# A change to a kernel

A Trainium2 kernel in Tile for eight cores. Each change is traced through the code before it is run; then its result is given, and at the end why.

## The reference

~~~python
import numpy as np
import jax
import jax.numpy as jnp
def _softmax(x, axis=-1):
    return jax.nn.softmax(x, axis=axis)
def _gelu(x):
    return jax.nn.gelu(x, approximate=True)
def _silu(x):
    return jax.nn.silu(x)
def _sigmoid(x):
    return jax.nn.sigmoid(x)
def _layernorm(x, axis=-1, eps=1e-05):
    m = jnp.mean(x, axis=axis, keepdims=True)
    v = jnp.var(x, axis=axis, keepdims=True)
    return (x - m) / jnp.sqrt(v + eps)
def _scatter_add(tgt, idx, src, axis=0):
    return tgt.at[idx].add(src)
def _segment_sum(src, seg, n):
    return jax.ops.segment_sum(src, seg, n)
kernel_name = 'mk_flamingo_gated_d1_seqx_r4_9af99c'
def setup_float32(seed: int=0):
    np.random.seed(seed)
    _w = jnp.asarray
    def _rec_inputs():
        import jax
        import jax.numpy as jnp
        _rk = jax.random.key(0)
        x = -0.0003929 + 0.9999 * jax.random.normal(jax.random.fold_in(_rk, 1), (8, 256, 256), jnp.float32)
        _lenS = 256 - jax.random.randint(jax.random.fold_in(_rk, 7), (8,), 0, max(1, 256 // 4) + 1, jnp.int32)
        _lenS2 = 120 - jax.random.randint(jax.random.fold_in(_rk, 8), (8,), 0, max(1, 120 // 4) + 1, jnp.int32)
        _ctx_1024P = jax.random.normal(jax.random.fold_in(_rk, 11), (8, 16, 256), jnp.float32)
        _ctx_1024c = jax.random.dirichlet(jax.random.fold_in(_rk, 511), 0.3 * jnp.ones((16,), jnp.float32), (8, 120))
        _ctx_1024t = jnp.einsum('bsk,bkd->bsd', _ctx_1024c, _ctx_1024P)
        _ctx_1024t = _ctx_1024t * jax.lax.rsqrt(jnp.mean(jnp.square(_ctx_1024t)) + 1e-12) * 0.953939
        ctx_1024 = 2.81802e-05 + 1.00001 * (_ctx_1024t + 0.3 * jax.random.normal(jax.random.fold_in(_rk, 611), (8, 120, 256), jnp.float32))
        _g = jax.random.normal(jax.random.fold_in(_rk, 9001), (2, 1), jnp.float32)
        _g = jnp.sign(_g) * jnp.maximum(jnp.abs(_g), 1.0) + (_g == 0) * 1.0
        g_xattn = _g[0]
        g_ffn = _g[1]
        return (x, ctx_1024, g_xattn, g_ffn)
    x, ctx_1024, g_xattn, g_ffn = _rec_inputs()
    def _L0_xattn_setup():
        import jax, jax.numpy as jnp
        import numpy as np
        QUERY_DIM = 256
        HIDDEN_DIM = 256
        key = jax.random.key(0)
        k1, k2, k3, k4 = jax.random.split(key, 4)
        query = jax.random.normal(k1, (8, 512, QUERY_DIM), dtype=jnp.float32)
        info = jax.random.normal(k2, (8, 512, HIDDEN_DIM), dtype=jnp.float32)
        bound = 1.0 / np.sqrt(QUERY_DIM)
        W = jax.random.uniform(k3, (HIDDEN_DIM, QUERY_DIM), jnp.float32, -bound, bound)
        b = jax.random.uniform(k4, (HIDDEN_DIM,), jnp.float32, -bound, bound)
        return {'query': query, 'info': info, 'W': W, 'b': b}
    _L0_xattn_all = _L0_xattn_setup()
    _L0_xattn_in = {k: v for k, v in _L0_xattn_all.items() if k in ('W', 'b')}
    del _L0_xattn_all
    def _L0_ffn_setup():
        import jax, jax.numpy as jnp
        import numpy as np
        N_HEADS = 4
        key = jax.random.key(0)
        k1, k2, k3, k4 = jax.random.split(key, 4)
        dmodel, n_experts, expert_size = (256, 64, 128)
        B, S = (4, 512)
        x = jax.random.normal(k1, (B, S, dmodel), dtype=jnp.float32)
        expert_sel = jax.random.normal(k2, (n_experts, dmodel), dtype=jnp.float32) * dmodel ** (-0.5)
        keys = jax.random.normal(k3, (n_experts, dmodel, expert_size), dtype=jnp.float32) * dmodel ** (-0.5)
        values = jax.random.normal(k4, (n_experts, expert_size, dmodel), dtype=jnp.float32) * (n_experts * expert_size) ** (-0.5)
        return {'x': x, 'expert_sel': expert_sel, 'keys': keys, 'values': values}
    _L0_ffn_all = _L0_ffn_setup()
    _L0_ffn_in = {k: v for k, v in _L0_ffn_all.items() if k in ('expert_sel', 'keys', 'values')}
    del _L0_ffn_all
    return {'x': x, 'ctx_1024': ctx_1024, 'g_xattn': g_xattn, 'g_ffn': g_ffn, 'L0_xattn_W': _L0_xattn_in['W'], 'L0_xattn_b': _L0_xattn_in['b'], 'L0_ffn_expert_sel': _L0_ffn_in['expert_sel'], 'L0_ffn_keys': _L0_ffn_in['keys'], 'L0_ffn_values': _L0_ffn_in['values']}
def reference_float32(x, ctx_1024, g_xattn, g_ffn, L0_xattn_W, L0_xattn_b, L0_ffn_expert_sel, L0_ffn_keys, L0_ffn_values):
    import jax
    import jax.numpy as jnp
    def _L0_xattn_ref(query, info, W, b):
        import jax, jax.numpy as jnp
        import numpy as np
        QUERY_DIM = 256
        HIDDEN_DIM = 256
        q = jnp.einsum('bsq,hq->bsh', query, W) + b
        scores = jax.nn.softmax(jnp.einsum('bsh,bmh->bsm', q, info), axis=-1)
        return jnp.einsum('bsm,bmh->bsh', scores, info)
    def _L0_ffn_ref(x, expert_sel, keys, values):
        import jax, jax.numpy as jnp
        import numpy as np
        N_HEADS = 4
        B, S, d = x.shape
        n_experts = keys.shape[0]
        xf = x.reshape(-1, d)
        N = xf.shape[0]
        logits = xf @ expert_sel.T
        sel = jax.nn.sigmoid(logits)
        sel_val, sel_idx = jax.lax.top_k(sel, N_HEADS)
        gates = jnp.zeros((N, n_experts), dtype=x.dtype)
        gates = gates.at[jnp.arange(N)[:, None], sel_idx].set(sel_val)
        h = jnp.einsum('nd,kde->nke', xf, keys)
        scores = jax.nn.relu(h) * gates[:, :, None]
        out = jnp.einsum('nke,kev->nv', scores, values)
        return out.reshape(B, S, -1)
    x = x + jnp.tanh(g_xattn[0]) * _L0_xattn_ref(_layernorm(x, axis=-1), ctx_1024, L0_xattn_W, L0_xattn_b)
    x = x + jnp.tanh(g_ffn[0]) * _L0_ffn_ref(_layernorm(x, axis=-1), L0_ffn_expert_sel, L0_ffn_keys, L0_ffn_values)
    return x
_drawn_inputs = setup_float32
def setup_float32(seed=0):
    import zlib
    import numpy as np
    out = dict(_drawn_inputs(seed))
    spreads = {}
    factors = {}
    for name, (base, spread) in spreads.items():
        noise = np.random.default_rng([zlib.crc32(name.encode()), seed]).standard_normal(out[name].shape)
        drawn = base * np.exp(spread * noise) if base else spread * noise
        out[name] = jnp.asarray(drawn.astype(out[name].dtype))
    for name, factor in factors.items():
        out[name] = (out[name] * factor).astype(out[name].dtype)
    return out
def setup_inputs():
    return {k: jnp.asarray(v).astype(jnp.bfloat16) for k, v in setup_float32(0).items()}
def reference(**inputs):
    out = reference_float32(**{k: v.astype(jnp.float32) for k, v in inputs.items()})
    return jax.tree.map(lambda v: v.astype(jnp.bfloat16), out)
~~~

## The kernel

This version passes the check below.

~~~python
from concourse import bass, mybir
from concourse.kernels.custom_comms.operand import get_peer_info
from concourse.libnrt import PhysicalAddress
from concourse.replica_groups import logical_to_physical_core_id
BF = mybir.dt.bfloat16
F32 = mybir.dt.float32
I32 = mybir.dt.int32
ALU = mybir.AluOpType
ACT = mybir.ActivationFunctionType
AX = mybir.AxisListType
ENG = mybir.EngineType
E = 64
C = 16
MC = 120
NS = 16
NSB = 64
T = 2
NB = E // 4
EPS = 1e-5
def input_shard_spec():
    return {
        "x": (("core_a", "core_b", "hbm"), None, None),
        "ctx_1024": (("core_a", "core_b", "hbm"), None, None),
    }
def core_address(logical, node):
    return PhysicalAddress.from_phys(logical_to_physical_core_id(logical, node), node_id=node)
def kernel(tc, ins, outs):
    nc = tc.nc
    x_d, ctx_d = ins["x"], ins["ctx_1024"]
    gx_d, gf_d = ins["g_xattn"], ins["g_ffn"]
    W_d, b_d = ins["L0_xattn_W"], ins["L0_xattn_b"]
    sel_d, keys_d, val_d = ins["L0_ffn_expert_sel"], ins["L0_ffn_keys"], ins["L0_ffn_values"]
    out = outs[0]
    V, A, P, G = nc.vector, nc.scalar, nc.tensor, nc.gpsimd
    with tc.sbuf_pool(name="sb", bufs=1) as sb, tc.psum_pool(name="ps", bufs=6) as ps, tc.psum_pool(name="pacc", bufs=1) as pacc, tc.manual_schedule():
        def st(name, shape, dt=F32):
            return sb.tile(shape, dt, name=name)
        def pt(shape, dt=F32):
            return ps.tile(shape, dt, name="w")
        x = st("x", [128, T, 256], BF)
        cx = st("cx", [MC, 384], BF)
        Wt = st("W", [128, 2, 256], BF)
        sel = st("sel", [E, 256], BF)
        bcol = st("bcol", [128, 2], BF)
        g2 = st("g2", [128, 2], BF)
        keys = st("keys", [128, E, 256], BF)
        vals = st("vals", [128, E, 256], BF)
        A.dma_start(out=x[:], in_=x_d[0].rearrange("(t p) d -> p t d", p=128))
        nc.sync.dma_start(out=Wt[:], in_=W_d.rearrange("(k p) q -> p k q", p=128))
        nc.sync.dma_start(out=cx[:, :256], in_=ctx_d[0])
        nc.sync.dma_start(out=sel[:], in_=sel_d[:, :])
        with nc.allow_non_contiguous_dma(reason="small"):
            nc.sync.dma_start(out=bcol[:], in_=b_d.rearrange("(k p) -> p k", p=128))
            nc.sync.dma_start(out=g2[:, 0:1], in_=gx_d.rearrange("(o i) -> o i", o=1).to_broadcast([128, 1]))
            nc.sync.dma_start(out=g2[:, 1:2], in_=gf_d.rearrange("(o i) -> o i", o=1).to_broadcast([128, 1]))
        EC = 8
        for c in range(E // EC):
            es = slice(c * EC, (c + 1) * EC)
            nc.sync.dma_start(out=keys[:, es], in_=keys_d[es].rearrange("e (p two) f -> p e (two f)", two=2))
        for c in range(E // EC):
            es = slice(c * EC, (c + 1) * EC)
            nc.sync.dma_start(out=vals[:, es], in_=val_d[es].rearrange("e f v -> f e v"))
        ones = st("ones", [128, 128], BF)
        V.memset(ones[:], 1.0)
        mhalf = st("mhalf", [128, T])
        V.memset(mhalf[:], -0.5)
        warm = st("warm", [128, 1])
        V.memset(warm[:], 0.0)
        A.activation(warm[:], warm[:], ACT.Exp)
        ident = st("ident", [128, 128], BF)
        G.affine_select(out=ident[:], in_=ones[:], compare_op=ALU.is_equal, fill=0.0, base=0, pattern=[[-1, 128]], channel_multiplier=1)
        U = st("U", [128, 128], BF)
        G.affine_select(out=U[:], in_=ones[:], compare_op=ALU.is_ge, fill=0.0, base=0, pattern=[[1, 128]], channel_multiplier=-1)
        ioc = st("ioc", [128, C, E], BF)
        G.iota(ioc[:], pattern=[[1, C], [0, E]], base=1, channel_multiplier=0, allow_small_or_imprecise_dtypes=True)
        pi = st("pi", [128, 1], I32)
        G.iota(pi[:], pattern=[[0, 1]], base=0, channel_multiplier=1)
        st1 = st("st1", [128, T, 6])
        mv1 = st("mv1", [128, T, 2])
        r1 = st("r1", [128, T])
        wsum = st("wsum", [128, 2])
        junk = st("junk", [128, 2, 256], BF)
        Wc = st("Wc", [128, 2, 256], BF)
        ctxT = st("ctxT", [128, 2, MC], BF)
        xT = st("xT", [128, 2, T, 128], BF)
        pxT = pt([128, 2, T, 128], BF)
        for t in range(T):
            for k in range(2):
                P.transpose(pxT[:, k, t, :], x[:, t, k * 128:(k + 1) * 128], ident[:])
        pctx = pt([128, 2, MC], BF)
        for k in range(2):
            P.transpose(pctx[:, k, :], cx[:, k * 128:(k + 1) * 128], ident[:MC, :MC])
        V.bn_stats(st1[:, 0, :], x[:, 0, :])
        A.activation(junk[:, 0, :], Wt[:, 0, :], ACT.Copy, scale=-1.0 / 256.0, accum_out=wsum[:, 0:1])
        V.tensor_reduce(wsum[:, 1:2], Wt[:, 1, :], axis=AX.X, op=ALU.add)
        A.copy(xT[:], pxT[:])
        V.bn_stats(st1[:, 1, :], x[:, 1, :])
        V.tensor_scalar(wsum[:, 1:2], wsum[:, 1:2], -1.0 / 256.0, None, ALU.mult)
        A.copy(ctxT[:], pctx[:])
        V.tensor_scalar(Wc[:, 0, :], Wt[:, 0, :], wsum[:, 0:1], None, ALU.add)
        V.tensor_scalar(Wc[:, 1, :], Wt[:, 1, :], wsum[:, 1:2], None, ALU.add)
        for t in range(T):
            V.bn_aggr(mv1[:, t, :], st1[:, t, :])
        G.tensor_scalar(r1[:], mv1[:, :, 1], EPS, None, ALU.add)
        G.tensor_tensor(r1[:], r1[:], mhalf[:], ALU.pow)
        bw = st("bw", [128, 2, 128], BF)
        G.tensor_copy(bw[:], bcol[:].unsqueeze(2).to_broadcast([128, 2, 128]))
        ssum = st("ssum", [E, 1])
        selc = st("selc", [E, 256])
        selh = st("selh", [E, 2, 256], BF)
        A.activation(junk[:E, 1, :], sel[:], ACT.Copy, scale=-1.0 / 256.0, accum_out=ssum[:])
        V.tensor_scalar(selc[:], sel[:], ssum[:], 0.5, ALU.add, ALU.mult)
        pM = pt([128, 2, MC])
        for k in range(2):
            for h in range(2):
                P.matmul(pM[:, k, :], lhsT=Wc[:, h, k * 128:(k + 1) * 128], rhs=ctxT[:, h, :], start=(h == 0), stop=(h == 1))
        M = st("M", [128, 2, MC], BF)
        A.activation(M[:], pM[:], ACT.Copy, scale=-1.0)
        A.copy(selh[:, 0, :], selc[:])
        V.tensor_tensor(selh[:, 1, :], selc[:], selh[:, 0, :], ALU.subtract)
        pcb = pt([128, MC])
        for h in range(2):
            P.matmul(pcb[:], lhsT=bw[:, h, :], rhs=ctxT[:, h, :], start=(h == 0), stop=(h == 1))
        cb = st("cb", [128, MC])
        V.tensor_copy(cb[:], pcb[:])
        psc = []
        for t in range(T):
            p_ = pt([128, MC])
            for k in range(2):
                P.matmul(p_[:], lhsT=xT[:, k, t, :], rhs=M[:, k, :], start=(k == 0), stop=(k == 1))
            psc.append(p_)
        th = st("th", [128, 2])
        A.activation(th[:], g2[:], ACT.Tanh)
        psel = pt([128, 2, 2, E], BF)
        for i in range(2):
            for k in range(2):
                P.transpose(psel[:, k, i, :], selh[:, i, k * 128:(k + 1) * 128], ident[:E, :E])
        selT = st("selT", [128, 2, 2, E], BF)
        A.copy(selT[:], psel[:])
        pcs = pt([MC, E])
        n = 0
        for k in range(2):
            for i in range(2):
                P.matmul(pcs[:], lhsT=ctxT[:, k, :], rhs=selT[:, k, i, :], start=(n == 0), stop=(n == 3))
                n += 1
        pat = [pacc.tile([128, 320], F32, name=f"pat{t}") for t in range(T)]
        nz = st("nz", [128, T, MC])
        nmx = st("nmx", [128, T])
        pe = st("pe", [128, T, MC])
        sume = st("sume", [128, T])
        pn = st("pn", [128, T, MC], BF)
        pTs = st("pTs", [MC, T, 128], BF)
        st2 = st("st2", [128, T, 6])
        mv2 = st("mv2", [128, T, 2])
        r2 = st("r2", [128, T])
        nb2 = st("nb2", [128, T])
        t8 = st("t8", [128, T, 8])
        mask = st("mask", [128, T, E], BF)
        gate = st("gate", [128, T, E], BF)
        posm = st("posm", [128, T, E], BF)
        xg = st("xg", [128, T, 256], BF)
        S = st("S", [128, T, C, E], BF)
        xs = st("xs", [128, 2, E, T, C], BF)
        x2 = st("x2", [128, T, 256])
        for t in range(T):
            V.scalar_tensor_tensor(nz[:, t, :], psc[t][:], r1[:, t:t + 1], cb[:], ALU.mult, ALU.subtract)
        for t in range(T):
            V.tensor_reduce(nmx[:, t:t + 1], nz[:, t, :], axis=AX.X, op=ALU.min)
            A.activation(pe[:, t, :], nz[:, t, :], ACT.Exp, bias=nmx[:, t:t + 1], scale=-1.0, accum_out=sume[:, t:t + 1])
        for t in range(T):
            P.matmul(pat[t][:, :256], lhsT=ident[:], rhs=x[:, t, :], start=True, stop=False)
            for k in range(2):
                for i in range(2):
                    P.matmul(pat[t][:, 256:320], lhsT=xT[:, k, t, :], rhs=selT[:, k, i, :], start=False, stop=False)
        V.tensor_copy(cx[:, 256:320], pcs[:])
        V.reciprocal(sume[:, 0:1], sume[:, 0:1])
        V.tensor_tensor(cx[:, 320:384], pcs[:], cx[:, 256:320], ALU.subtract)
        V.tensor_scalar(pn[:, 0, :], pe[:, 0, :], sume[:, 0:1], th[:, 0:1], ALU.mult, ALU.mult)
        V.reciprocal(sume[:, 1:2], sume[:, 1:2])
        V.tensor_scalar(pn[:, 1, :], pe[:, 1, :], sume[:, 1:2], th[:, 0:1], ALU.mult, ALU.mult)
        ppT = []
        for t in range(T):
            p_ = pt([MC, 128], BF)
            P.transpose(p_[:], pn[:, t, :], ident[:])
            ppT.append(p_)
            A.copy(pTs[:, t], p_[:])
        for t in range(T):
            P.matmul(pat[t][:, 256:320], lhsT=pTs[:, t, :], rhs=cx[:, 320:384], start=False, stop=False)
            P.matmul(pat[t][:], lhsT=pTs[:, t, :], rhs=cx[:, :320], start=False, stop=True)
        rep = st("rep", [128, E, T, C], BF)
        G.tensor_copy(rep[:], ident[:].rearrange("p (t e) -> p e t", t=T).unsqueeze(3).to_broadcast([128, E, T, C]))
        ibl = st("ibl", [128, T, NSB])
        for t in range(T):
            for u in range(T):
                G.iota(ibl[u * E:(u + 1) * E, t], pattern=[[1, NSB]], base=0 if t == u else -1000, channel_multiplier=0, allow_small_or_imprecise_dtypes=True)
        Ls = st("Ls", [128, 128], BF)
        G.affine_select(out=Ls[:].rearrange("p (a e) -> p a e", a=2), in_=ones[:].rearrange("p (a e) -> p a e", a=2), compare_op=ALU.is_gt, fill=0.0, base=0, pattern=[[0, 2], [1, E]], channel_multiplier=-1)
        kk = st("kk", [128, 7])
        G.iota(kk[:], pattern=[[16, 7]], base=16, channel_multiplier=0, allow_small_or_imprecise_dtypes=True)
        ones7 = st("ones7", [128, 7])
        G.memset(ones7[:], 1.0)
        neg16 = st("neg16", [128, 128], BF)
        G.memset(neg16[:], -16.0)
        ecb = st("ecb", [128, 1], BF)
        G.iota(ecb[:], pattern=[[0, 1]], base=0, channel_multiplier=1, allow_small_or_imprecise_dtypes=True)
        mdup = st("mdup", [128, T, 2, E], BF)
        def top4(t):
            V.max(t8[:, t, :], pat[t][:, 256:320])
            V.tensor_scalar(mask[:, t, :], pat[t][:, 256:320], t8[:, t, 3:4], None, ALU.is_ge)
            p_ = pt([128, E])
            P.matmul(p_[:], lhsT=U[:], rhs=mask[:, t, :], start=True, stop=True)
            return p_
        def rstd(t):
            V.bn_aggr(mv2[:, t, :], st2[:, t, :])
            G.tensor_scalar(r2[:, t:t + 1], mv2[:, t, 1:2], EPS, None, ALU.add)
            G.tensor_tensor(r2[:, t:t + 1], r2[:, t:t + 1], mhalf[:, 0:1], ALU.pow)
        ppos0 = top4(0)
        V.bn_stats(st2[:, 0, :], pat[0][:, :256])
        V.max(t8[:, 1, :], pat[1][:, 256:320])
        rstd(0)
        V.tensor_scalar(mask[:, 1, :], pat[1][:, 256:320], t8[:, 1, 3:4], None, ALU.is_ge)
        ppos1 = pt([128, E])
        P.matmul(ppos1[:], lhsT=U[:], rhs=mask[:, 1, :], start=True, stop=True)
        V.bn_stats(st2[:, 1, :], pat[1][:, :256])
        V.tensor_tensor(posm[:, 0, :], ppos0[:], mask[:, 0, :], ALU.mult)
        rstd(1)
        V.tensor_tensor(posm[:, 1, :], ppos1[:], mask[:, 1, :], ALU.mult)
        V.tensor_copy(mdup[:], mask[:].unsqueeze(2).to_broadcast([128, T, 2, E]))
        pcnt = pt([128, T])
        for t in range(T):
            P.matmul(pcnt[:, t:t + 1], lhsT=mdup[:, t].rearrange("p a e -> p (a e)"), rhs=ones[:, 0:1], start=True, stop=True)
        cm = st("cm", [128, 1])
        nbt = st("nbt", [128, 7])
        nb = st("nb", [128, 1])
        nbb = st("nbb", [128, 1], BF)
        sbs = st("sbs", [128, 1])
        Dm = st("Dm", [128, T, NSB])
        Ge = st("Ge", [128, T, NSB])
        Sel = st("Sel", [128, T, NSB], BF)
        Vm = st("Vm", [128, T, NSB], BF)
        ids = st("ids", [1, NSB + 1], I32)
        V.tensor_tensor(S[:, 0], ioc[:], posm[:, 0, :].unsqueeze(1).to_broadcast([128, C, E]), ALU.is_equal)
        V.scalar_tensor_tensor(nb2[:, 0:1], mv2[:, 0, 0:1], -1.0, r2[:, 0:1], ALU.mult, ALU.mult)
        A.activation(gate[:, 0, :], pat[0][:, 256:320], ACT.Tanh, scale=r2[:, 0:1])
        A.activation(xg[:, 0, :], pat[0][:, :256], ACT.Identity, bias=nb2[:, 0:1], scale=r2[:, 0:1])
        V.tensor_reduce(cm[:], pcnt[:], axis=AX.X, op=ALU.max)
        V.tensor_scalar(gate[:, 0, :], gate[:, 0, :], 0.5, 0.5, ALU.mult, ALU.add)
        V.scalar_tensor_tensor(nbt[:], kk[:], cm[:], ones7[:], ALU.is_lt, ALU.mult, accum_out=nb[:])
        V.tensor_tensor(S[:, 0], S[:, 0], gate[:, 0, :].unsqueeze(1).to_broadcast([128, C, E]), ALU.mult)
        V.tensor_copy(nbb[:], nb[:])
        V.scalar_tensor_tensor(nb2[:, 1:2], mv2[:, 1, 0:1], -1.0, r2[:, 1:2], ALU.mult, ALU.mult)
        A.activation(gate[:, 1, :], pat[1][:, 256:320], ACT.Tanh, scale=r2[:, 1:2])
        A.activation(xg[:, 1, :], pat[1][:, :256], ACT.Identity, bias=nb2[:, 1:2], scale=r2[:, 1:2])
        psb = pt([128, 2])
        P.matmul(psb[:, 0:1], lhsT=Ls[:E, :], rhs=nbb[:E, :], start=True, stop=True)
        P.matmul(psb[:1, 1:2], lhsT=ones[:E, 0:1], rhs=nbb[:E, :], start=True, stop=True)
        V.tensor_tensor(S[:, 1], ioc[:], posm[:, 1, :].unsqueeze(1).to_broadcast([128, C, E]), ALU.is_equal)
        V.tensor_copy(sbs[:], psb[:, 0:1])
        V.tensor_scalar(gate[:, 1, :], gate[:, 1, :], 0.5, 0.5, ALU.mult, ALU.add)
        V.tensor_scalar(Dm[:], ibl[:], sbs[:], None, ALU.subtract)
        V.tensor_tensor(S[:, 1], S[:, 1], gate[:, 1, :].unsqueeze(1).to_broadcast([128, C, E]), ALU.mult)
        V.tensor_scalar(Ge[:], Dm[:], 0.0, None, ALU.is_ge)
        def gather(t, cc):
            for k in range(2):
                pg = pt([128, 8, E])
                P.matmul(pg[:], lhsT=xg[:, t, k::2], rhs=S[:, t, cc * 8:(cc + 1) * 8, :], start=True, stop=True)
                dst = xs[:, k, :, t, cc * 8:(cc + 1) * 8].rearrange("p e c -> p c e")
                (A.copy if k == 0 else V.tensor_copy)(dst, pg[:])
        gather(0, 0)
        ptr = pt([128, 2, 128], BF)
        P.transpose(ptr[:, 0], posm[:].rearrange("p t e -> p (t e)"), ident[:])
        V.scalar_tensor_tensor(Sel[:], Dm[:], nb[:], Ge[:], ALU.is_lt, ALU.mult)
        V.scalar_tensor_tensor(Vm[:], Dm[:], 1.0, Sel[:], ALU.add, ALU.mult)
        gather(0, 1)
        P.transpose(ptr[:, 1], gate[:].rearrange("p t e -> p (t e)"), ident[:])
        pgT = st("pgT", [128, 2, 128], BF)
        A.copy(pgT[:], ptr[:])
        posT, gateT = pgT[:, 0], pgT[:, 1]
        pid_ = pt([1, NSB])
        P.matmul(pid_[:], lhsT=ecb[:E, :], rhs=Sel[:E, 0, :], start=True, stop=True)
        V.tensor_copy(ids[:, :NSB], pid_[:])
        V.tensor_copy(ids[:, NSB:], psb[:1, 1:2])
        gather(1, 0)
        gather(1, 1)
        for t in range(T):
            A.copy(x2[:, t, :], pat[t][:, :256])
        pq = st("pq", [128, 2], I32)
        V.tensor_scalar(pq[:, 0:1], pi[:], 15, None, ALU.bitwise_and)
        V.tensor_scalar(pq[:, 1:2], pi[:], 16, None, ALU.bitwise_and)
        pf = st("pf", [128, 2])
        cidx = st("cidx", [128, 2])
        V.tensor_copy(pf[:], pq[:])
        V.tensor_scalar(pf[:, 1:2], pf[:, 1:2], 1.0 / 16.0, None, ALU.mult)
        V.tensor_scalar(pf[:, 0:1], pf[:, 0:1], 301.0, None, ALU.add)
        V.tensor_tensor(cidx[:, 1:2], pf[:, 0:1], pf[:, 1:2], ALU.mult)
        V.tensor_tensor(cidx[:, 0:1], pf[:, 0:1], cidx[:, 1:2], ALU.subtract)
        V.tensor_scalar(cidx[:], cidx[:], -300.0, None, ALU.add)
        repS = st("repS", [T * NS, NS, T, C], BF)
        G.tensor_copy(repS[:], ident[:T * NS, :T * NS].rearrange("p (t e) -> p e t", t=T).unsqueeze(3).to_broadcast([T * NS, NS, T, C]))
        hS = st("hS", [128, NS // 4, 640], BF)
        G.memset(hS[:], 0.0)
        every = st("every", [128, 8, T, 256], BF)
        G.memset(every[:], 0.0)
        pR = st("pR", [128, NB, 128], BF)
        SmT = st("SmT", [128, T, NB, 128], BF)
        def rep_rows(q):
            pst = pt([128, 4, 128])
            for j in range(4):
                b = q * 4 + j
                P.matmul(pst[:, j, :], lhsT=rep[:, b * 4:(b + 1) * 4].rearrange("p e t c -> p (e t c)"), rhs=posT, start=True, stop=True)
            A.copy(pR[:, q * 4:(q + 1) * 4, :], pst[:])
            for t in range(T):
                V.tensor_scalar(SmT[:, t, q * 4:(q + 1) * 4, :], pR[:, q * 4:(q + 1) * 4, :], cidx[:, t:t + 1], None, ALU.is_equal)
        pbS = st("pbS", [128, 2, T, NS], BF)
        Ss = st("Ss", [128, T, C, NS], BF)
        xsS = st("xsS", [128, 2, NS, T, C], BF)
        posbT = st("posbT", [T * NS, 128], BF)
        pRS = st("pRS", [128, 4, 128], BF)
        SmS = st("SmS", [128, T, 4, 128], BF)
        YS = st("YS", [128, 4, 256], BF)
        def spill_positions(b0):
            bs = slice(b0, b0 + NS)
            ppb = pt([128, 2, T, NS])
            P.matmul(ppb[:, 0], lhsT=posT, rhs=Sel[:, :, bs], start=True, stop=False)
            P.matmul(ppb[:, 0], lhsT=neg16[:], rhs=Vm[:, :, bs], start=False, stop=True)
            P.matmul(ppb[:, 1], lhsT=gateT, rhs=Sel[:, :, bs], start=True, stop=True)
            return ppb
        def spill_gather(ppb):
            V.tensor_copy(pbS[:], ppb[:])
            for t in range(T):
                V.tensor_tensor(Ss[:, t], ioc[:, :, :NS], pbS[:, 0, t].unsqueeze(1).to_broadcast([128, C, NS]), ALU.is_equal)
            for t in range(T):
                V.tensor_tensor(Ss[:, t], Ss[:, t], pbS[:, 1, t].unsqueeze(1).to_broadcast([128, C, NS]), ALU.mult)
            for t in range(T):
                pg = pt([128, 2, C, NS])
                for k in range(2):
                    P.matmul(pg[:, k], lhsT=xg[:, t, k::2], rhs=Ss[:, t], start=True, stop=True)
                A.copy(xsS[:, :, :, t, :].rearrange("p k b c -> p k c b"), pg[:])
        def spill_onehots():
            ppt = pt([T * NS, 128], BF)
            P.transpose(ppt[:], pbS[:, 0].rearrange("p t b -> p (t b)"), ident[:])
            A.copy(posbT[:], ppt[:])
            pst = pt([128, 4, 128])
            for j in range(4):
                P.matmul(pst[:, j, :], lhsT=repS[:, j * 4:(j + 1) * 4].rearrange("p e t c -> p (e t c)"), rhs=posbT[:], start=True, stop=True)
            A.copy(pRS[:], pst[:])
            for t in range(T):
                V.tensor_scalar(SmS[:, t], pRS[:], cidx[:, t:t + 1], None, ALU.is_equal)
        def spill_ids(b0):
            _, eids = nc.values_load_multi_w_load_instructions(ids[0:1, b0:b0 + NS], engines=[ENG.PE], min_val=0, max_val=E - 1, skip_runtime_bounds_check_because="the ids are a 0/1 column selection of 0..63")
            return eids
        def spill_up(eids):
            ph = pt([128, NS, 32])
            for b in range(NS):
                for k in range(2):
                    P.matmul(ph[:, b, :], lhsT=keys[:, bass.ds(eids[b], 1), k * 128:(k + 1) * 128].rearrange("p o f -> p (o f)"), rhs=xsS[:, k, b].rearrange("p t c -> p (t c)"), start=(k == 0), stop=(k == 1))
                    if b < NS - 1 or k == 0:
                        yield
            A.activation(hS[:].rearrange("p g (j q) -> p g j q", q=160)[:, :, :, :32], ph[:].rearrange("p (g j) c -> p g j c", j=4), ACT.Relu)
            yield
            yield
        def spill_down(eids):
            for bb in range(2):
                py = pt([128, 2, 256])
                for i in range(2):
                    for j in range(4):
                        b = (bb * 2 + i) * 4 + j
                        P.matmul(py[:, i, :], lhsT=hS[:, bb * 2 + i, j * 128:(j + 1) * 128], rhs=vals[:, bass.ds(eids[b], 1), :].rearrange("p o f -> p (o f)"), start=(j == 0), stop=(j == 3))
                if bb == 0:
                    A.activation(YS[:, bb * 2:bb * 2 + 2], py[:], ACT.Copy, scale=th[:, 1:2])
                else:
                    V.tensor_scalar(YS[:, bb * 2:bb * 2 + 2], py[:], th[:, 1:2], None, ALU.mult)
        def spill_combine(stop, ts=(0, 1)):
            for j in range(4):
                for t in ts:
                    P.matmul(pat[t][:, :256], lhsT=SmS[:, t, j, :], rhs=YS[:, j, :], start=False, stop=stop and j == 3)
        hT = st("hT", [128, E * 32], BF)
        Y = st("Y", [128, NB, 256], BF)
        def up(q):
            ph = pt([128, 16, 32])
            for j in range(16):
                e = q * 16 + j
                for k in range(2):
                    P.matmul(ph[:, j, :], lhsT=keys[:, e, k * 128:(k + 1) * 128], rhs=xs[:, k, e].rearrange("p t c -> p (t c)"), start=(k == 0), stop=(k == 1))
            A.activation(hT[:, q * 512:(q + 1) * 512], ph[:].rearrange("p a b -> p (a b)"), ACT.Relu)
        def down(b0):
            py = pt([128, 2, 256])
            for i in range(2):
                for j in range(4):
                    e = (b0 + i) * 4 + j
                    P.matmul(py[32 * j:32 * (j + 1), i, :], lhsT=hT[:, e * 32:(e + 1) * 32], rhs=vals[:, e, :], start=True, stop=True)
            if b0 % 4 == 0:
                A.activation(Y[:, b0:b0 + 2, :], py[:], ACT.Copy, scale=th[:, 1:2])
            else:
                V.tensor_scalar(Y[:, b0:b0 + 2, :], py[:], th[:, 1:2], None, ALU.mult)
        def combine(b0, ts=(0, 1)):
            for b in (b0, b0 + 1):
                for t in ts:
                    P.matmul(pat[t][:, :256], lhsT=SmT[:, t, b, :], rhs=Y[:, b, :], start=(b == 0), stop=False)
        rep_rows(0)
        up(0)
        ppb = spill_positions(0)
        rep_rows(1)
        up(1)
        spill_gather(ppb)
        up(2)
        rep_rows(2)
        eids = spill_ids(0)
        up(3)
        rep_rows(3)
        spill_onehots()
        cnt = nc.values_load(ids[0:1, NSB:NSB + 1], engines=[ENG.PE, ENG.Activation, ENG.DVE], min_val=0, max_val=NSB, skip_runtime_bounds_check_because="a count of at most 64 blocks")
        sp = spill_up(eids)
        for b0 in range(0, NB, 2):
            down(b0)
            if b0:
                combine(b0 - 2)
            if b0 < 8:
                for _ in range(8):
                    next(sp)
        next(sp)
        spill_down(eids)
        for t in range(T):
            combine(NB - 2, (t,))
            spill_combine(True, (t,))
        ob = st("ob", [128, T, 256], BF)
        for t in range(T):
            V.tensor_tensor(ob[:, t, :], pat[t][:, :256], x2[:, t, :], ALU.add)
        with tc.collective(replica_groups=[list(range(8))], shared_outs=[every[:]], sems=T) as cc:
            for arm in tc.SwitchCoreId([ENG.Pool]):
                rank = arm.logical % 8
                base = arm.logical - rank
                home = core_address(base, arm.node_id_4)
                if rank:
                    peer = get_peer_info(arm.pa, home)
                    for t in range(T):
                        cc.remote_dma(every[:, rank, t, :], ob[:, t, :], remote_sem=cc.sems[t], pid=peer.peer_pid, routing_id=peer.peer_routing_id, dma_engine_mask=peer.peer_dma_mask)
                else:
                    cc.wait_entry_barrier(synchronizes=[every[:]])
                    n = sum(bin(get_peer_info(core_address(base + r, arm.node_id_4), home).peer_dma_mask).count("1") for r in range(1, 8))
                    for t in range(T):
                        cc.wait_inc(cc.sems[t], n, acquire=[every[:, 1:, t, :]])
        ov = out.rearrange("r (t p) v -> p r t v", p=128)
        for t in range(T):
            A.dma_start(out=ov[:, 0, t, :], in_=ob[:, t, :])
        for t in range(T):
            nc.sync.dma_start(out=ov[:, 1:, t, :], in_=every[:, 1:, t, :])
~~~

## The check

Each version is built for the chip and then run in the instruction-level simulator with its race detector on. The run must end, and the outputs must be finite and agree with the reference within bounds. A version can fail by a data race, a semaphore race, a deadlock, NaN or inf, wrong values, a read of memory that it has not written, or a refusal by the build. The simulator fills memory that was never written with NaN and refuses most reads of bytes that still belong to an earlier tile. Tile gives a tile its slot at its first write; tiles of one tag take their slots in the order in which the code first writes them, while other ready work may be reordered; a deadlock over slots is found when the kernel is built. The race detector takes semaphore waits and drains, with what follows from them, as order. Queue order serves between TensorE's matmuls and transposes, except in the row-tile case below; on another engine it does not order a compute instruction's write after an earlier compute instruction's read, whatever the distance. It also counts as data races, when nothing orders them, two engines on one PSUM bank and 32-partition quadrant, reads included; two matmuls from different row tiles of one tiling mode into one bank and quadrant; and two Pool instructions in which different Q7 cores both read or both write the same 16 partitions, the cores being counted from each operand's start partition. A wait on an engine's compute instruction covers its earlier compute instructions. Most reads of SBUF or PSUM bytes last written under another tensor's name are refused, padding included.

## Change 1, to the kernel above

~~~diff
--- before.py
+++ after.py
@@ -46,20 +46,26 @@
         keys = st("keys", [128, E, 256], BF)
         vals = st("vals", [128, E, 256], BF)
         A.dma_start(out=x[:], in_=x_d[0].rearrange("(t p) d -> p t d", p=128))
+        EC = 8
+        def load_keys(c):
+            es = slice(c * EC, (c + 1) * EC)
+            nc.sync.dma_start(out=keys[:, es], in_=keys_d[es].rearrange("e (p two) f -> p e (two f)", two=2))
+        def load_vals(c):
+            es = slice(c * EC, (c + 1) * EC)
+            nc.sync.dma_start(out=vals[:, es], in_=val_d[es].rearrange("e f v -> f e v"))
         nc.sync.dma_start(out=Wt[:], in_=W_d.rearrange("(k p) q -> p k q", p=128))
         nc.sync.dma_start(out=cx[:, :256], in_=ctx_d[0])
         nc.sync.dma_start(out=sel[:], in_=sel_d[:, :])
         with nc.allow_non_contiguous_dma(reason="small"):
             nc.sync.dma_start(out=bcol[:], in_=b_d.rearrange("(k p) -> p k", p=128))
+        load_keys(0)
+        with nc.allow_non_contiguous_dma(reason="small"):
             nc.sync.dma_start(out=g2[:, 0:1], in_=gx_d.rearrange("(o i) -> o i", o=1).to_broadcast([128, 1]))
             nc.sync.dma_start(out=g2[:, 1:2], in_=gf_d.rearrange("(o i) -> o i", o=1).to_broadcast([128, 1]))
-        EC = 8
+        for c in range(1, E // EC):
+            load_keys(c)
         for c in range(E // EC):
-            es = slice(c * EC, (c + 1) * EC)
-            nc.sync.dma_start(out=keys[:, es], in_=keys_d[es].rearrange("e (p two) f -> p e (two f)", two=2))
-        for c in range(E // EC):
-            es = slice(c * EC, (c + 1) * EC)
-            nc.sync.dma_start(out=vals[:, es], in_=val_d[es].rearrange("e f v -> f e v"))
+            load_vals(c)
         ones = st("ones", [128, 128], BF)
         V.memset(ones[:], 1.0)
         mhalf = st("mhalf", [128, T])
@@ -67,14 +73,25 @@
         warm = st("warm", [128, 1])
         V.memset(warm[:], 0.0)
         A.activation(warm[:], warm[:], ACT.Exp)
+        pi = st("pi", [128, 1], I32)
+        G.iota(pi[:], pattern=[[0, 1]], base=0, channel_multiplier=1)
         ident = st("ident", [128, 128], BF)
         G.affine_select(out=ident[:], in_=ones[:], compare_op=ALU.is_equal, fill=0.0, base=0, pattern=[[-1, 128]], channel_multiplier=1)
         U = st("U", [128, 128], BF)
         G.affine_select(out=U[:], in_=ones[:], compare_op=ALU.is_ge, fill=0.0, base=0, pattern=[[1, 128]], channel_multiplier=-1)
         ioc = st("ioc", [128, C, E], BF)
         G.iota(ioc[:], pattern=[[1, C], [0, E]], base=1, channel_multiplier=0, allow_small_or_imprecise_dtypes=True)
-        pi = st("pi", [128, 1], I32)
-        G.iota(pi[:], pattern=[[0, 1]], base=0, channel_multiplier=1)
+        pq = st("pq", [128, 2], I32)
+        V.tensor_scalar(pq[:, 0:1], pi[:], 15, None, ALU.bitwise_and)
+        V.tensor_scalar(pq[:, 1:2], pi[:], 16, None, ALU.bitwise_and)
+        pf = st("pf", [128, 2])
+        cidx = st("cidx", [128, 2])
+        V.tensor_copy(pf[:], pq[:])
+        V.tensor_scalar(pf[:, 1:2], pf[:, 1:2], 1.0 / 16.0, None, ALU.mult)
+        V.tensor_scalar(pf[:, 0:1], pf[:, 0:1], 301.0, None, ALU.add)
+        V.tensor_tensor(cidx[:, 1:2], pf[:, 0:1], pf[:, 1:2], ALU.mult)
+        V.tensor_tensor(cidx[:, 0:1], pf[:, 0:1], cidx[:, 1:2], ALU.subtract)
+        V.tensor_scalar(cidx[:], cidx[:], -300.0, None, ALU.add)
         st1 = st("st1", [128, T, 6])
         mv1 = st("mv1", [128, T, 2])
         r1 = st("r1", [128, T])
@@ -103,13 +120,13 @@
             V.bn_aggr(mv1[:, t, :], st1[:, t, :])
         G.tensor_scalar(r1[:], mv1[:, :, 1], EPS, None, ALU.add)
         G.tensor_tensor(r1[:], r1[:], mhalf[:], ALU.pow)
-        bw = st("bw", [128, 2, 128], BF)
-        G.tensor_copy(bw[:], bcol[:].unsqueeze(2).to_broadcast([128, 2, 128]))
         ssum = st("ssum", [E, 1])
         selc = st("selc", [E, 256])
         selh = st("selh", [E, 2, 256], BF)
         A.activation(junk[:E, 1, :], sel[:], ACT.Copy, scale=-1.0 / 256.0, accum_out=ssum[:])
         V.tensor_scalar(selc[:], sel[:], ssum[:], 0.5, ALU.add, ALU.mult)
+        bw = st("bw", [128, 2, 128], BF)
+        V.tensor_copy(bw[:], bcol[:].unsqueeze(2).to_broadcast([128, 2, 128]))
         pM = pt([128, 2, MC])
         for k in range(2):
             for h in range(2):
@@ -117,12 +134,12 @@
         M = st("M", [128, 2, MC], BF)
         A.activation(M[:], pM[:], ACT.Copy, scale=-1.0)
         A.copy(selh[:, 0, :], selc[:])
-        V.tensor_tensor(selh[:, 1, :], selc[:], selh[:, 0, :], ALU.subtract)
         pcb = pt([128, MC])
         for h in range(2):
             P.matmul(pcb[:], lhsT=bw[:, h, :], rhs=ctxT[:, h, :], start=(h == 0), stop=(h == 1))
         cb = st("cb", [128, MC])
         V.tensor_copy(cb[:], pcb[:])
+        V.tensor_tensor(selh[:, 1, :], selc[:], selh[:, 0, :], ALU.subtract)
         psc = []
         for t in range(T):
             p_ = pt([128, MC])
@@ -143,7 +160,7 @@
             for i in range(2):
                 P.matmul(pcs[:], lhsT=ctxT[:, k, :], rhs=selT[:, k, i, :], start=(n == 0), stop=(n == 3))
                 n += 1
-        pat = [pacc.tile([128, 320], F32, name=f"pat{t}") for t in range(T)]
+        pat = [pacc.tile([128, 512], F32, name=f"pat{t}") for t in range(T)]
         nz = st("nz", [128, T, MC])
         nmx = st("nmx", [128, T])
         pe = st("pe", [128, T, MC])
@@ -173,8 +190,8 @@
                 for i in range(2):
                     P.matmul(pat[t][:, 256:320], lhsT=xT[:, k, t, :], rhs=selT[:, k, i, :], start=False, stop=False)
         V.tensor_copy(cx[:, 256:320], pcs[:])
+        V.tensor_tensor(cx[:, 320:384], pcs[:], cx[:, 256:320], ALU.subtract)
         V.reciprocal(sume[:, 0:1], sume[:, 0:1])
-        V.tensor_tensor(cx[:, 320:384], pcs[:], cx[:, 256:320], ALU.subtract)
         V.tensor_scalar(pn[:, 0, :], pe[:, 0, :], sume[:, 0:1], th[:, 0:1], ALU.mult, ALU.mult)
         V.reciprocal(sume[:, 1:2], sume[:, 1:2])
         V.tensor_scalar(pn[:, 1, :], pe[:, 1, :], sume[:, 1:2], th[:, 0:1], ALU.mult, ALU.mult)
@@ -186,7 +203,7 @@
             A.copy(pTs[:, t], p_[:])
         for t in range(T):
             P.matmul(pat[t][:, 256:320], lhsT=pTs[:, t, :], rhs=cx[:, 320:384], start=False, stop=False)
-            P.matmul(pat[t][:], lhsT=pTs[:, t, :], rhs=cx[:, :320], start=False, stop=True)
+            P.matmul(pat[t][:, :320], lhsT=pTs[:, t, :], rhs=cx[:, :320], start=False, stop=True)
         rep = st("rep", [128, E, T, C], BF)
         G.tensor_copy(rep[:], ident[:].rearrange("p (t e) -> p e t", t=T).unsqueeze(3).to_broadcast([128, E, T, C]))
         ibl = st("ibl", [128, T, NSB])
@@ -207,26 +224,51 @@
         def top4(t):
             V.max(t8[:, t, :], pat[t][:, 256:320])
             V.tensor_scalar(mask[:, t, :], pat[t][:, 256:320], t8[:, t, 3:4], None, ALU.is_ge)
-            p_ = pt([128, E])
-            P.matmul(p_[:], lhsT=U[:], rhs=mask[:, t, :], start=True, stop=True)
-            return p_
+            P.matmul(pat[t][:, 320:384], lhsT=U[:], rhs=mask[:, t, :], start=True, stop=True)
         def rstd(t):
             V.bn_aggr(mv2[:, t, :], st2[:, t, :])
             G.tensor_scalar(r2[:, t:t + 1], mv2[:, t, 1:2], EPS, None, ALU.add)
             G.tensor_tensor(r2[:, t:t + 1], r2[:, t:t + 1], mhalf[:, 0:1], ALU.pow)
-        ppos0 = top4(0)
+        top4(0)
         V.bn_stats(st2[:, 0, :], pat[0][:, :256])
         V.max(t8[:, 1, :], pat[1][:, 256:320])
         rstd(0)
         V.tensor_scalar(mask[:, 1, :], pat[1][:, 256:320], t8[:, 1, 3:4], None, ALU.is_ge)
-        ppos1 = pt([128, E])
-        P.matmul(ppos1[:], lhsT=U[:], rhs=mask[:, 1, :], start=True, stop=True)
+        P.matmul(pat[1][:, 320:384], lhsT=U[:], rhs=mask[:, 1, :], start=True, stop=True)
         V.bn_stats(st2[:, 1, :], pat[1][:, :256])
-        V.tensor_tensor(posm[:, 0, :], ppos0[:], mask[:, 0, :], ALU.mult)
+        V.tensor_tensor(posm[:, 0, :], pat[0][:, 320:384], mask[:, 0, :], ALU.mult)
         rstd(1)
-        V.tensor_tensor(posm[:, 1, :], ppos1[:], mask[:, 1, :], ALU.mult)
+        V.tensor_tensor(posm[:, 1, :], pat[1][:, 320:384], mask[:, 1, :], ALU.mult)
         V.tensor_copy(mdup[:], mask[:].unsqueeze(2).to_broadcast([128, T, 2, E]))
-        pcnt = pt([128, T])
+        V.tensor_tensor(S[:, 0], ioc[:], posm[:, 0, :].unsqueeze(1).to_broadcast([128, C, E]), ALU.is_equal)
+        V.scalar_tensor_tensor(nb2[:, 0:1], mv2[:, 0, 0:1], -1.0, r2[:, 0:1], ALU.mult, ALU.mult)
+        A.activation(gate[:, 0, :], pat[0][:, 256:320], ACT.Tanh, scale=r2[:, 0:1])
+        A.activation(xg[:, 0, :], pat[0][:, :256], ACT.Identity, bias=nb2[:, 0:1], scale=r2[:, 0:1])
+        V.tensor_scalar(gate[:, 0, :], gate[:, 0, :], 0.5, 0.5, ALU.mult, ALU.add)
+        V.tensor_tensor(S[:, 0], S[:, 0], gate[:, 0, :].unsqueeze(1).to_broadcast([128, C, E]), ALU.mult)
+        V.scalar_tensor_tensor(nb2[:, 1:2], mv2[:, 1, 0:1], -1.0, r2[:, 1:2], ALU.mult, ALU.mult)
+        A.activation(gate[:, 1, :], pat[1][:, 256:320], ACT.Tanh, scale=r2[:, 1:2])
+        A.activation(xg[:, 1, :], pat[1][:, :256], ACT.Identity, bias=nb2[:, 1:2], scale=r2[:, 1:2])
+        V.tensor_tensor(S[:, 1], ioc[:], posm[:, 1, :].unsqueeze(1).to_broadcast([128, C, E]), ALU.is_equal)
+        V.tensor_scalar(gate[:, 1, :], gate[:, 1, :], 0.5, 0.5, ALU.mult, ALU.add)
+        V.tensor_tensor(S[:, 1], S[:, 1], gate[:, 1, :].unsqueeze(1).to_broadcast([128, C, E]), ALU.mult)
+        def gather(t, cc):
+            for k in range(2):
+                pg = pt([128, 8, E])
+                P.matmul(pg[:], lhsT=xg[:, t, k::2], rhs=S[:, t, cc * 8:(cc + 1) * 8, :], start=True, stop=True)
+                dst = xs[:, k, :, t, cc * 8:(cc + 1) * 8].rearrange("p e c -> p c e")
+                (A.copy if k == 0 else V.tensor_copy)(dst, pg[:])
+        gather(0, 0)
+        ptr = pt([128, 2, 128], BF)
+        P.transpose(ptr[:, 0], posm[:].rearrange("p t e -> p (t e)"), ident[:])
+        gather(0, 1)
+        P.transpose(ptr[:, 1], gate[:].rearrange("p t e -> p (t e)"), ident[:])
+        pgT = st("pgT", [128, 2, 128], BF)
+        A.copy(pgT[:], ptr[:])
+        posT, gateT = pgT[:, 0], pgT[:, 1]
+        gather(1, 0)
+        gather(1, 1)
+        pcnt, psb, pid_ = pat[0][:, 384:386], pat[0][:, 388:390], pat[1][:1, 384:384 + NSB]
         for t in range(T):
             P.matmul(pcnt[:, t:t + 1], lhsT=mdup[:, t].rearrange("p a e -> p (a e)"), rhs=ones[:, 0:1], start=True, stop=True)
         cm = st("cm", [128, 1])
@@ -239,62 +281,21 @@
         Sel = st("Sel", [128, T, NSB], BF)
         Vm = st("Vm", [128, T, NSB], BF)
         ids = st("ids", [1, NSB + 1], I32)
-        V.tensor_tensor(S[:, 0], ioc[:], posm[:, 0, :].unsqueeze(1).to_broadcast([128, C, E]), ALU.is_equal)
-        V.scalar_tensor_tensor(nb2[:, 0:1], mv2[:, 0, 0:1], -1.0, r2[:, 0:1], ALU.mult, ALU.mult)
-        A.activation(gate[:, 0, :], pat[0][:, 256:320], ACT.Tanh, scale=r2[:, 0:1])
-        A.activation(xg[:, 0, :], pat[0][:, :256], ACT.Identity, bias=nb2[:, 0:1], scale=r2[:, 0:1])
-        V.tensor_reduce(cm[:], pcnt[:], axis=AX.X, op=ALU.max)
-        V.tensor_scalar(gate[:, 0, :], gate[:, 0, :], 0.5, 0.5, ALU.mult, ALU.add)
+        V.tensor_reduce(cm[:], pcnt, axis=AX.X, op=ALU.max)
         V.scalar_tensor_tensor(nbt[:], kk[:], cm[:], ones7[:], ALU.is_lt, ALU.mult, accum_out=nb[:])
-        V.tensor_tensor(S[:, 0], S[:, 0], gate[:, 0, :].unsqueeze(1).to_broadcast([128, C, E]), ALU.mult)
         V.tensor_copy(nbb[:], nb[:])
-        V.scalar_tensor_tensor(nb2[:, 1:2], mv2[:, 1, 0:1], -1.0, r2[:, 1:2], ALU.mult, ALU.mult)
-        A.activation(gate[:, 1, :], pat[1][:, 256:320], ACT.Tanh, scale=r2[:, 1:2])
-        A.activation(xg[:, 1, :], pat[1][:, :256], ACT.Identity, bias=nb2[:, 1:2], scale=r2[:, 1:2])
-        psb = pt([128, 2])
-        P.matmul(psb[:, 0:1], lhsT=Ls[:E, :], rhs=nbb[:E, :], start=True, stop=True)
-        P.matmul(psb[:1, 1:2], lhsT=ones[:E, 0:1], rhs=nbb[:E, :], start=True, stop=True)
-        V.tensor_tensor(S[:, 1], ioc[:], posm[:, 1, :].unsqueeze(1).to_broadcast([128, C, E]), ALU.is_equal)
-        V.tensor_copy(sbs[:], psb[:, 0:1])
-        V.tensor_scalar(gate[:, 1, :], gate[:, 1, :], 0.5, 0.5, ALU.mult, ALU.add)
-        V.tensor_scalar(Dm[:], ibl[:], sbs[:], None, ALU.subtract)
-        V.tensor_tensor(S[:, 1], S[:, 1], gate[:, 1, :].unsqueeze(1).to_broadcast([128, C, E]), ALU.mult)
-        V.tensor_scalar(Ge[:], Dm[:], 0.0, None, ALU.is_ge)
-        def gather(t, cc):
-            for k in range(2):
-                pg = pt([128, 8, E])
-                P.matmul(pg[:], lhsT=xg[:, t, k::2], rhs=S[:, t, cc * 8:(cc + 1) * 8, :], start=True, stop=True)
-                dst = xs[:, k, :, t, cc * 8:(cc + 1) * 8].rearrange("p e c -> p c e")
-                (A.copy if k == 0 else V.tensor_copy)(dst, pg[:])
-        gather(0, 0)
-        ptr = pt([128, 2, 128], BF)
-        P.transpose(ptr[:, 0], posm[:].rearrange("p t e -> p (t e)"), ident[:])
-        V.scalar_tensor_tensor(Sel[:], Dm[:], nb[:], Ge[:], ALU.is_lt, ALU.mult)
-        V.scalar_tensor_tensor(Vm[:], Dm[:], 1.0, Sel[:], ALU.add, ALU.mult)
-        gather(0, 1)
-        P.transpose(ptr[:, 1], gate[:].rearrange("p t e -> p (t e)"), ident[:])
-        pgT = st("pgT", [128, 2, 128], BF)
-        A.copy(pgT[:], ptr[:])
-        posT, gateT = pgT[:, 0], pgT[:, 1]
-        pid_ = pt([1, NSB])
-        P.matmul(pid_[:], lhsT=ecb[:E, :], rhs=Sel[:E, 0, :], start=True, stop=True)
-        V.tensor_copy(ids[:, :NSB], pid_[:])
-        V.tensor_copy(ids[:, NSB:], psb[:1, 1:2])
-        gather(1, 0)
-        gather(1, 1)
-        for t in range(T):
-            A.copy(x2[:, t, :], pat[t][:, :256])
-        pq = st("pq", [128, 2], I32)
-        V.tensor_scalar(pq[:, 0:1], pi[:], 15, None, ALU.bitwise_and)
-        V.tensor_scalar(pq[:, 1:2], pi[:], 16, None, ALU.bitwise_and)
-        pf = st("pf", [128, 2])
-        cidx = st("cidx", [128, 2])
-        V.tensor_copy(pf[:], pq[:])
-        V.tensor_scalar(pf[:, 1:2], pf[:, 1:2], 1.0 / 16.0, None, ALU.mult)
-        V.tensor_scalar(pf[:, 0:1], pf[:, 0:1], 301.0, None, ALU.add)
-        V.tensor_tensor(cidx[:, 1:2], pf[:, 0:1], pf[:, 1:2], ALU.mult)
-        V.tensor_tensor(cidx[:, 0:1], pf[:, 0:1], cidx[:, 1:2], ALU.subtract)
-        V.tensor_scalar(cidx[:], cidx[:], -300.0, None, ALU.add)
+        def spill_starts():
+            P.matmul(psb[:, 0:1], lhsT=Ls[:E, :], rhs=nbb[:E, :], start=True, stop=True)
+            P.matmul(psb[:1, 1:2], lhsT=ones[:E, 0:1], rhs=nbb[:E, :], start=True, stop=True)
+            V.tensor_copy(sbs[:], psb[:, 0:1])
+            V.tensor_scalar(Dm[:], ibl[:], sbs[:], None, ALU.subtract)
+            V.tensor_copy(ids[:, NSB:], psb[:1, 1:2])
+            V.tensor_scalar(Ge[:], Dm[:], 0.0, None, ALU.is_ge)
+            V.scalar_tensor_tensor(Sel[:], Dm[:], nb[:], Ge[:], ALU.is_lt, ALU.mult)
+            V.scalar_tensor_tensor(Vm[:], Dm[:], 1.0, Sel[:], ALU.add, ALU.mult)
+        def spill_experts():
+            P.matmul(pid_, lhsT=ecb[:E, :], rhs=Sel[:E, 0, :], start=True, stop=True)
+            V.tensor_copy(ids[:, :NSB], pid_)
         repS = st("repS", [T * NS, NS, T, C], BF)
         G.tensor_copy(repS[:], ident[:T * NS, :T * NS].rearrange("p (t e) -> p e t", t=T).unsqueeze(3).to_broadcast([T * NS, NS, T, C]))
         hS = st("hS", [128, NS // 4, 640], BF)
@@ -309,6 +310,7 @@
                 b = q * 4 + j
                 P.matmul(pst[:, j, :], lhsT=rep[:, b * 4:(b + 1) * 4].rearrange("p e t c -> p (e t c)"), rhs=posT, start=True, stop=True)
             A.copy(pR[:, q * 4:(q + 1) * 4, :], pst[:])
+        def slot_masks(q):
             for t in range(T):
                 V.tensor_scalar(SmT[:, t, q * 4:(q + 1) * 4, :], pR[:, q * 4:(q + 1) * 4, :], cidx[:, t:t + 1], None, ALU.is_equal)
         pbS = st("pbS", [128, 2, T, NS], BF)
@@ -320,13 +322,13 @@
         YS = st("YS", [128, 4, 256], BF)
         def spill_positions(b0):
             bs = slice(b0, b0 + NS)
-            ppb = pt([128, 2, T, NS])
+            ppb = pat[0][:, 392:392 + 4 * NS].rearrange("p (a t b) -> p a t b", a=2, t=T)
             P.matmul(ppb[:, 0], lhsT=posT, rhs=Sel[:, :, bs], start=True, stop=False)
             P.matmul(ppb[:, 0], lhsT=neg16[:], rhs=Vm[:, :, bs], start=False, stop=True)
             P.matmul(ppb[:, 1], lhsT=gateT, rhs=Sel[:, :, bs], start=True, stop=True)
             return ppb
         def spill_gather(ppb):
-            V.tensor_copy(pbS[:], ppb[:])
+            V.tensor_copy(pbS[:], ppb)
             for t in range(T):
                 V.tensor_tensor(Ss[:, t], ioc[:, :, :NS], pbS[:, 0, t].unsqueeze(1).to_broadcast([128, C, NS]), ALU.is_equal)
             for t in range(T):
@@ -335,7 +337,7 @@
                 pg = pt([128, 2, C, NS])
                 for k in range(2):
                     P.matmul(pg[:, k], lhsT=xg[:, t, k::2], rhs=Ss[:, t], start=True, stop=True)
-                A.copy(xsS[:, :, :, t, :].rearrange("p k b c -> p k c b"), pg[:])
+                (A.copy if t == 0 else V.tensor_copy)(xsS[:, :, :, t, :].rearrange("p k b c -> p k c b"), pg[:])
         def spill_onehots():
             ppt = pt([T * NS, 128], BF)
             P.transpose(ppt[:], pbS[:, 0].rearrange("p t b -> p (t b)"), ident[:])
@@ -366,10 +368,8 @@
                     for j in range(4):
                         b = (bb * 2 + i) * 4 + j
                         P.matmul(py[:, i, :], lhsT=hS[:, bb * 2 + i, j * 128:(j + 1) * 128], rhs=vals[:, bass.ds(eids[b], 1), :].rearrange("p o f -> p (o f)"), start=(j == 0), stop=(j == 3))
-                if bb == 0:
-                    A.activation(YS[:, bb * 2:bb * 2 + 2], py[:], ACT.Copy, scale=th[:, 1:2])
-                else:
-                    V.tensor_scalar(YS[:, bb * 2:bb * 2 + 2], py[:], th[:, 1:2], None, ALU.mult)
+                A.activation(YS[:, bb * 2], py[:, 0, :], ACT.Copy, scale=th[:, 1:2])
+                V.tensor_scalar(YS[:, bb * 2 + 1], py[:, 1, :], th[:, 1:2], None, ALU.mult)
         def spill_combine(stop, ts=(0, 1)):
             for j in range(4):
                 for t in ts:
@@ -382,7 +382,11 @@
                 e = q * 16 + j
                 for k in range(2):
                     P.matmul(ph[:, j, :], lhsT=keys[:, e, k * 128:(k + 1) * 128], rhs=xs[:, k, e].rearrange("p t c -> p (t c)"), start=(k == 0), stop=(k == 1))
-            A.activation(hT[:, q * 512:(q + 1) * 512], ph[:].rearrange("p a b -> p (a b)"), ACT.Relu)
+            h = hT[:, q * 512:(q + 1) * 512]
+            if q % 2 == 0:
+                A.activation(h, ph[:].rearrange("p a b -> p (a b)"), ACT.Relu)
+            else:
+                V.tensor_scalar(h, ph[:].rearrange("p a b -> p (a b)"), 0.0, None, ALU.max)
         def down(b0):
             py = pt([128, 2, 256])
             for i in range(2):
@@ -397,30 +401,54 @@
             for b in (b0, b0 + 1):
                 for t in ts:
                     P.matmul(pat[t][:, :256], lhsT=SmT[:, t, b, :], rhs=Y[:, b, :], start=(b == 0), stop=False)
+        up(0)
+        spill_starts()
         rep_rows(0)
-        up(0)
+        up(1)
+        rep_rows(1)
+        slot_masks(0)
+        up(2)
+        spill_experts()
+        for t in range(T):
+            A.copy(x2[:, t, :], pat[t][:, :256])
+        cnt = nc.values_load(ids[0:1, NSB:NSB + 1], engines=[ENG.PE, ENG.Activation, ENG.DVE], min_val=0, max_val=NSB, skip_runtime_bounds_check_because="a count of at most 64 blocks")
+        with tc.If(cnt > NS):
+            for b0 in range(NS, NSB, NS):
+                spill_gather(spill_positions(b0))
+                eids = spill_ids(b0)
+                for _ in spill_up(eids):
+                    pass
+                spill_onehots()
+                spill_down(eids)
+                for t in range(T):
+                    pc = pt([128, 256])
+                    for j in range(4):
+                        P.matmul(pc[:], lhsT=SmS[:, t, j, :], rhs=YS[:, j, :], start=(j == 0), stop=(j == 3))
+                    V.tensor_tensor(x2[:, t, :], pc[:], x2[:, t, :], ALU.add)
         ppb = spill_positions(0)
-        rep_rows(1)
-        up(1)
-        spill_gather(ppb)
-        up(2)
         rep_rows(2)
-        eids = spill_ids(0)
         up(3)
         rep_rows(3)
-        spill_onehots()
-        cnt = nc.values_load(ids[0:1, NSB:NSB + 1], engines=[ENG.PE, ENG.Activation, ENG.DVE], min_val=0, max_val=NSB, skip_runtime_bounds_check_because="a count of at most 64 blocks")
+        slot_masks(1)
+        spill_gather(ppb)
+        eids = spill_ids(0)
+        slot_masks(2)
+        slot_masks(3)
         sp = spill_up(eids)
+        LAG = 2
         for b0 in range(0, NB, 2):
             down(b0)
-            if b0:
-                combine(b0 - 2)
+            if b0 >= 2 * LAG:
+                combine(b0 - 2 * LAG)
             if b0 < 8:
                 for _ in range(8):
                     next(sp)
+            if b0 == 2:
+                spill_onehots()
         next(sp)
         spill_down(eids)
         for t in range(T):
+            combine(NB - 4, (t,))
             combine(NB - 2, (t,))
             spill_combine(True, (t,))
         ob = st("ob", [128, T, 256], BF)
~~~

### Trace

1. The hunks in order.
   - DMAs: `load_keys(0)` is issued before the g2 loads; destinations are the same.
   - `pi`, `pq`, `pf`, `cidx` move to the start.
   - `bw` goes from Pool to Vector. Two Vector subtracts shift.
   - `pat` grows from 320 to 512 columns.
   - Position counts go into `pat[t][:, 320:384]`.
   - The S, gate, xg and gather block moves ahead of the counts. `pcnt`, `psb` and `pid_` become slices of `pat`.
   - `spill_starts`, `spill_experts` and `slot_masks` are split out. `ppb` becomes `pat[0][:, 392:456]`.
   - One `xsS` copy and half of the `YS` evacuation go to Vector. Odd `up` calls use Vector max.
   - A `tc.If(cnt > NS)` is added, and the final loop combines with `LAG = 2`.

2. Does PSUM still fit? `pat` is 512 × 4 = 2048 bytes, one bank per t, so two banks. Pool `ps` has six slots of tag `w`; its largest tiles, such as `pt([128, 8, E])`, are 512 fp32, one bank. 6 + 2 = 8 banks, exactly the memory. The old 320-column tile was also padded to a bank, so nothing grows.

3. Do the slices of `pat[0]` collide? 0:256 holds x, 256:320 logits, 320:384 positions, 384:386 `pcnt`, 388:390 `psb`, 392:456 `ppb` (4 × 16 = 64). `pat[1]` holds `pid_` at 384:448. All are disjoint and end below 512. Columns 386:388 and 390:392 are never read. `psb[:, 1:2]` is written on partition 0 only and read only as `psb[:1, 1:2]`.

4. Does a `start=True` into such a slice break an open sum? The Trainium skill's PSUM page says the first matmul of a group clears written bits over the whole bank in its quadrants, while the data stays. The U matmul with start into 320:384 comes after `P.matmul(pat[t][:, :320], ..., stop=True)`, and mask is computed from that finished sum. Later readers (`bn_stats`, gate, xg, x2) want data only. The next sum in 0:256 opens with `start=(b == 0)`.

5. Can one of the starts fall between `combine(0)` and the end? In code order the starts into these banks are U, `pcnt`, `psb`, `pid_`, those of `spill_positions` inside the If, and `spill_positions(0)`. All precede the loop. In the loop, `combine(0)` first runs at b0 = 4; after it only combine and spill_combine touch `pat`. Inside `spill_positions`, the second matmul on `ppb[:, 0]` has `start=False` right after its opener, and `ppb[:, 1]` starts only after that pair is complete. TensorE keeps this order.

6. Is there a row-tile conflict in `pat[0]`? `psb` uses `Ls[:E, :]` and `ones[:E, 0:1]`, both K = 64 from partition 0, the same row tile. `pcnt` and `ppb` use K = 128. `pid_` is also K = 64 from partition 0. No two different row tiles of one mode meet in one bank.

7. Do two engines now meet unordered in a bank? Places: `py[:, 0, :]` on Scalar with `py[:, 1, :]` on Vector, a read against a read in one bank; Scalar's x2 copies beside Vector's reads of `psb` and `pid_`; PE's `ppb` writes after the x2 copies. Each pair is within one named tensor, accessed through views of it, and Tile serializes any same-bank pair of two engines within a tensor, so each later access gets a wait. The YS halves lose overlap but are ordered.

8. Slots of `w`, counted by hand. psc are 4 and 5, psel 6, pcs 7, ppT 8 and 9, and the first gather tile takes psc0's slot. psc0's reader, the `nz` line, is earlier. `ptr` is written after two gather tiles and read after two more, with one slot held. In the last loop, counting from `ph` of spill_up: py(2), ppt, pst, py(4), py(6), then py(8) is the sixth after it.

9. When is that `ph` last read? The generator yields 31 times among 32 matmuls, so the 32nd `next` issues the last matmul and the Relu. Four trips of eight (b0 = 0, 2, 4, 6) give 32, so Relu precedes `down(8)` in code. The extra `next(sp)` meets the second trailing yield and does not raise. No cycle over slots.

10. Loop coverage: b0 = 4 runs combine(0), b0 = 8 runs combine(4), b0 = 14 runs combine(10). Then `combine(NB - 4)` and `combine(NB - 2)` cover 12 to 15. All 16 blocks are added once per t, then `spill_combine(True)`. `slot_masks` 0 to 3 are all before the loop, each after its `rep_rows`. `spill_onehots` at b0 == 2 writes `SmS` before `spill_combine` reads it, and `pbS` was written by `spill_gather`.

11. Are the moved values ready? `cidx` comes from `pi`, now issued first on Pool. `spill_starts` reads `nbb`, `nb`, `ibl`, `Ls`, all written above. `ids[:, NSB:]` is written in `spill_starts` and `ids[:, :NSB]` in `spill_experts`, both before the loads. `posT` and `gateT` come from `pgT`, copied after both transposes, and gate for t = 1 is final by then. xs is full before `up(0)`.

12. Operands. `V.tensor_copy(xsS[...], pg[:])` has three free dims, as does the `mdup` copy. `V.tensor_scalar(h, ph, 0.0, None, ALU.max)` reads one PSUM tensor and writes SBUF bf16; it equals Relu. `V.tensor_tensor(x2, pc[:], x2, ALU.add)` has one PSUM input. The `bw` copy is SBUF to SBUF. Pool lost an instruction and gained none; all reordered Pool operands start at partition 0.

13. The If. Its body uses PE, Scalar and Vector only, and `cnt` is loaded on those three. The passing version handled only blocks 0 to 15, so on these inputs cnt very likely stays at or below 16 and the branch is skipped. Is anything written only there and read after? `pbS`, `Ss`, `xsS`, `posbT`, `pRS`, `SmS`, `YS` are all rewritten after it, and `hS` has its memset. x2 is written before. If taken, `pc` opens its own group and x2 carries the sum, which `ob` adds: right values too.

14. Could waits inside a skipped block be missed afterwards, for instance the vals DMA wait met first in `spill_down`? How Tile merges its clocks at the end of an If is not shown. Tile claims all semaphores as its own work, so this remains a residual doubt, as do PE registers for four sets of 16 ids, of which one set is live at a time.

15. No fault was found. The riskiest new accesses are the scratch columns in the accumulator banks; they close with `start=(b == 0)` in combine, which opens the sum after the last scratch start. The forecast is a pass, with the If as the remaining risk.

Verdict before the run: it passes the check (chance of passing: 81 in 100).

### Result

The version passed the check.

## Why change 1 passed

A near version gave wrong values:

~~~text
AssertionError: relative error 3.919786e-02 > 2e-2
assert 0.03919785962461132 < 0.02
~~~

From that version to this one (the hunks that bear on the fault; 17 others are left out):

~~~diff
--- before.py
+++ after.py
@@ -405,15 +406,33 @@
         rep_rows(0)
         up(1)
+        rep_rows(1)
+        slot_masks(0)
+        up(2)
         spill_experts()
+        for t in range(T):
+            A.copy(x2[:, t, :], pat[t][:, :256])
+        cnt = nc.values_load(ids[0:1, NSB:NSB + 1], engines=[ENG.PE, ENG.Activation, ENG.DVE], min_val=0, max_val=NSB, skip_runtime_bounds_check_because="a count of at most 64 blocks")
+        with tc.If(cnt > NS):
+            for b0 in range(NS, NSB, NS):
+                spill_gather(spill_positions(b0))
+                eids = spill_ids(b0)
+                for _ in spill_up(eids):
+                    pass
+                spill_onehots()
+                spill_down(eids)
+                for t in range(T):
+                    pc = pt([128, 256])
+                    for j in range(4):
+                        P.matmul(pc[:], lhsT=SmS[:, t, j, :], rhs=YS[:, j, :], start=(j == 0), stop=(j == 3))
+                    V.tensor_tensor(x2[:, t, :], pc[:], x2[:, t, :], ALU.add)
         ppb = spill_positions(0)
-        eids = spill_ids(0)
-        rep_rows(1)
-        up(2)
         rep_rows(2)
         up(3)
+        rep_rows(3)
+        slot_masks(1)
         spill_gather(ppb)
-        for t in range(T):
-            A.copy(x2[:, t, :], pat[t][:, :256])
-        rep_rows(3)
+        eids = spill_ids(0)
+        slot_masks(2)
+        slot_masks(3)
         sp = spill_up(eids)
         LAG = 2
@@ -428,5 +447,4 @@
                 spill_onehots()
         next(sp)
-        combine(NB - 6)
         spill_down(eids)
         for t in range(T):
~~~

Every block of `Y` must enter `pat` exactly once, and the lagged loop is where that could most easily break. `if b0 >= 2 * LAG: combine(b0 - 2 * LAG)` with `LAG = 2` and `NB = 16` runs `combine(0)` at b0 = 4 up to `combine(10)` at b0 = 14. These calls cover blocks 0 to 11. `combine(NB - 4, (t,))` and `combine(NB - 2, (t,))` add 12 to 15.

The hunks printed as bearing on the fault show `LAG = 2` as an unchanged line and no change to the loop's `combine` call, so the near version is read as having this same loop; it adds `combine(NB - 6)` after `next(sp)`. `NB - 6` is 10, so blocks 10 and 11, experts 40 to 47, are added a second time for both t. The matmuls carry `start=(b == 0)`, which is false there. The Trainium skill's PSUM page says such a matmul adds where the bit is set, so the sum doubles those terms without an error. That fits `relative error 3.919786e-02 > 2e-2`: finite, but too large. The message names no line; the count of additions is what ties it to this call.

The near version also lacks the `tc.If(cnt > NS)` block. The starting kernel lacks it too and passed on these inputs, so its absence is not the cause. The deciding rule comes from the code: count each block's additions.

On a chip. No chip run of this version is shown, and a pass in the simulator leaves that open.

The trace in hindsight. Step 10 decided it: its list of `combine` calls covers 0 to 15 once each, which is exactly what the near version breaks.

Step 5 says "after it only combine and spill_combine touch `pat`". This is false: `V.tensor_tensor(ob[:, t, :], pat[t][:, :256], x2[:, t, :], ALU.add)` reads it afterwards. No start follows `combine(0)`, so that step's finding stands. Step 1 says that half of the `YS` evacuation goes to Vector; half was there before, for `bb == 1`, and the change only splits each `py` between Scalar and Vector.

Step 14 rested on Tile's unshown handling of waits around the If, and step 13 on a likely count. The pass shows that the build accepts the block and its registers; the taken branch is likely not run. Step 15 ranks the scratch columns as riskiest, and they passed.

To carry over. When a change delays an accumulation by a lag, list the blocks the loop adds and those added after it, and check that each appears exactly once; in PSUM a repeated non-start matmul inside the still open sum adds silently where the bit is set.
